# A change to a kernel

A Trainium2 kernel in raw Bass. Each change is traced through the code before it is run; then its result is given, and at the end why.

## The inputs

From the reference program:

~~~python
kernel_name = 'mk_gnn_preln_d1_gnn_r8_3109e3'
_drawn_inputs = setup_inputs
def setup_inputs(seed: int=0):
    np.random.seed(seed)
    _w = jnp.asarray
    def _rec_inputs():
        import jax
        import jax.numpy as jnp
        _gk = jax.random.key(seed)
        x = -0.0003713 + 1 * jax.random.normal(jax.random.fold_in(_gk, 1), (6250, 256), jnp.float32)
        _s = jax.random.randint(jax.random.fold_in(_gk, 2), (100000,), 0, 6250, jnp.int32)
        _d = jax.random.randint(jax.random.fold_in(_gk, 3), (100000,), 0, 6250, jnp.int32)
        _loop = jnp.arange(6250, dtype=jnp.int32)
        src = jnp.concatenate([_s, _d, _loop])
        dst = jnp.concatenate([_d, _s, _loop])
        _o = jnp.argsort(dst, stable=True)
        src = src[_o]
        dst = dst[_o]
        edge_attr_65 = 0.000166551 + 1.00014 * jax.random.normal(jax.random.fold_in(_gk, 11), (206250, 65), jnp.float32)
        return (x, src, dst, edge_attr_65)
    x, src, dst, edge_attr_65 = _rec_inputs()
    def _L0_gnn_setup():
        import jax, jax.numpy as jnp
        import numpy as np
        N_NODES = 6250
        N_EDGES = 100000
        D = 256
        F_EDGE = 64
        LN_EPS = 1e-05
        key = jax.random.key(seed)
        ks = jax.random.split(key, 12)
        s = 0.05
        return {'x': jax.random.normal(ks[0], (N_NODES, D), jnp.float32), 'edge_index': jax.random.randint(ks[1], (2, N_EDGES), 0, N_NODES, jnp.int64), 'edge_attr': jax.random.normal(ks[2], (N_EDGES, F_EDGE + 1), jnp.float32), 'W_e1': jax.random.normal(ks[3], (D, F_EDGE), jnp.float32) * s, 'b_e1': jnp.zeros((D,), jnp.float32), 'W_e2': jax.random.normal(ks[4], (D, D), jnp.float32) * s, 'b_e2': jnp.zeros((D,), jnp.float32), 'W_le': jax.random.normal(ks[5], (D, D), jnp.float32) * s, 'b_le': jnp.zeros((D,), jnp.float32), 'W_g1': jax.random.normal(ks[6], (D, D), jnp.float32) * s, 'b_g1': jnp.zeros((D,), jnp.float32), 'ln_g': jnp.ones((D,), jnp.float32), 'ln_b': jnp.zeros((D,), jnp.float32), 'W_g2': jax.random.normal(ks[7], (D, D), jnp.float32) * s, 'b_g2': jnp.zeros((D,), jnp.float32)}
    _L0_gnn_all = _L0_gnn_setup()
    _L0_gnn_in = {k: v for k, v in _L0_gnn_all.items() if k in ('W_e1', 'b_e1', 'W_e2', 'b_e2', 'W_le', 'b_le', 'W_g1', 'b_g1', 'ln_g', 'ln_b', 'W_g2', 'b_g2')}
    del _L0_gnn_all
    return {'x': x, 'src': src, 'dst': dst, 'edge_attr_65': edge_attr_65, 'L0_gnn_W_e1': _L0_gnn_in['W_e1'], 'L0_gnn_b_e1': _L0_gnn_in['b_e1'], 'L0_gnn_W_e2': _L0_gnn_in['W_e2'], 'L0_gnn_b_e2': _L0_gnn_in['b_e2'], 'L0_gnn_W_le': _L0_gnn_in['W_le'], 'L0_gnn_b_le': _L0_gnn_in['b_le'], 'L0_gnn_W_g1': _L0_gnn_in['W_g1'], 'L0_gnn_b_g1': _L0_gnn_in['b_g1'], 'L0_gnn_ln_g': _L0_gnn_in['ln_g'], 'L0_gnn_ln_b': _L0_gnn_in['ln_b'], 'L0_gnn_W_g2': _L0_gnn_in['W_g2'], 'L0_gnn_b_g2': _L0_gnn_in['b_g2']}
def setup_inputs(seed=0):
    import zlib
    import numpy as np
    out = dict(_drawn_inputs(seed))
    spreads = {'L0_gnn_b_e1': (0.0, 2.0),
     'L0_gnn_b_e2': (0.0, 0.445),
     'L0_gnn_b_le': (0.0, 0.1),
     'L0_gnn_b_g1': (0.0, 2.0),
     'L0_gnn_ln_g': (1.0, 0.2),
     'L0_gnn_ln_b': (0.0, 0.1),
     'L0_gnn_b_g2': (0.0, 0.1)}
    factors = {'edge_attr_65': 4.079, 'L0_gnn_W_e1': 4.893}
    for name, (base, spread) in spreads.items():
        noise = np.random.default_rng([zlib.crc32(name.encode()), seed]).standard_normal(out[name].shape)
        drawn = base * np.exp(spread * noise) if base else spread * noise
        out[name] = jnp.asarray(drawn.astype(out[name].dtype))
    for name, factor in factors.items():
        out[name] = (out[name] * factor).astype(out[name].dtype)
    return out
~~~

## The kernel

This version passes the check below. Parts that the changes do not touch are left out, as marked.

~~~python
import concourse.bass as bass
from concourse import mybir
from contextlib import ExitStack
F32 = mybir.dt.float32
F32R = mybir.dt.float32r
I32 = mybir.dt.int32
ALU = mybir.AluOpType
ACT = mybir.ActivationFunctionType
AX = mybir.AxisListType
N = 6250
E = 206250
D = 256
F = 64
EPS = 1e-05
P = 128
NT = 49
NP = NT * P
LAST = N - (NT - 1) * P
ST = 125
NS = E // ST
TILES = (E + P - 1) // P
FULL = E // P
TAIL = E - FULL * P
UNITS = TILES // 4
GU = 7
# ... lines 26 to 36 stand in the diff
LATE = 8
FIRST = 8
ASIDE = 4
COUNT = 12
OWN = 9
HOLD = 2
NXT = 3
TILE_AFTER = {g: 6 * ((g - 3) // GU) + (g - 3) % GU for g in range(3, GROUPS) if (g - 3) % GU < GU - 1}
NEED = 8
NODE_GROUPS = [(4 * g, min(4, NT - 4 * g)) for g in range((NT + 3) // 4)]
def gnn(nc, x, src, dst, src_m, dst_m, pol_m, pol, first, attrT, attr_m, W_e1T, b_e1, b_e1r, W_e2, b_e2, W_leT, b_le,
        W_g1T, b_g1, ln_g, ln_b, W_g2T, b_g2, out):
    ctx = ExitStack()
    with ctx:
        tables = nc.dram_tensor("gather_table", [NP, D], F32, kind="Internal").ap()
        aggd = nc.dram_tensor("aggregate_table", [NP + P, D], F32, kind="Internal").ap()
        def sb(name, shape, dt=F32, c=ctx):
            return c.enter_context(nc.sbuf_tensor(name, shape, dt))
        def sem(name, c=ctx):
            return c.enter_context(nc.semaphore(name))
        bank = [ctx.enter_context(nc.psum_tensor(f"bank{i}", [P, 512], F32)) for i in range(8)]
        ident = sb("ident", [P, P])
        ones = sb("ones", [P, P])
# ... lines 60 to 66 stand in the diff
        onr = sb("onr", [P, P], F32R)
        eps = sb("eps", [P, 1])
        sidx = sb("sidx", [P, TILES], I32)
        slot = sb("slot", [P, TILES])
        gt = sb("gt", [P, TILES])
        base = sb("base", [P, GROUPS])
        base_i = sb("base_i", [1, GROUPS], I32)
        flag_i = sb("flag_i", [1, 1], I32)
        b1 = sb("b1", [P, 2])
        wc = sb("wc", [P, 2, D])
        c2 = sb("c2", [P, D])
        ble = sb("ble", [P, D])
        lng = sb("lng", [P, 2])
        lnb = sb("lnb", [P, 2])
        wg1 = sb("wg1", [P, 2, D])
        wg2 = sb("wg2", [P, 2, D])
        st = sb("st", [P, NT, 6])
        mv = sb("mv", [P, NT, 2])
        rs = sb("rs", [P, NT])
# ... lines 86 to 93 stand in the diff
            iota_i = sb("iota_i", [P, P], I32, c)
            dst_i = sb("dst_i", [P, TILES], I32, c)
            first_i = sb("first_i", [P, GROUPS], I32, c)
            need_i = sb("need_i", [P, NEED, GU], I32, c)
            need = sb("need", [P, GROUPS], F32, c)
            low2 = sb("low2", [P, 5], F32, c)
            bad = sb("bad", [P, 1], F32, c)
            s_w = sem("s_w", c)
            s_i = sem("s_i", c)
            s_m = sem("s_m", c)
            s_io = sem("s_io", c)
            s_z = sem("s_zp", c)
            s_c = sem("s_c", c)
            s_v = sem("s_v", c)
            s_bad = sem("s_bad", c)
# ... lines 109 to 115 stand in the diff
                (wle[:, :, :], W_leT.rearrange("(k p) n -> p k n", p=P)),
                (bg1[:, :], b_g1[None, :]),
                (lng[:, :], ln_g),
                (lnb[:, :], ln_b),
                (bg2[:, :], b_g2[None, :]),
            ]
            edges = [
                (dst_i[:, 0:FULL], dst_m), (dst_i[0:TAIL, FULL:TILES], dst[FULL * P:E][:, None]),
                (sidx[:, 0:FULL], src_m), (sidx[0:TAIL, FULL:TILES], src[FULL * P:E][:, None]),
                (gt[:, 0:FULL], pol_m), (gt[0:TAIL, FULL:TILES], pol[FULL * P:E][:, None]),
                (first_i[:, :], first[None, :].broadcast_to([P, GROUPS])),
            ]
            def weights(eng):
                for dst_ap, src_ap in loads:
                    eng.dma_start(dst_ap, src_ap).then_inc(s_w, 16)
            def indices(eng):
                eng.wait_ge(s_z, 3)
                for dst_ap, src_ap in edges:
                    eng.dma_start(dst_ap, src_ap).then_inc(s_i, 16)
            def gpsimd(eng):
                eng.memset(dst_i[:, FULL:TILES], 2 * NP).then_inc(s_z, 1)
                eng.memset(sidx[:, FULL:TILES], 0).then_inc(s_z, 1)
                eng.memset(gt[:, FULL:TILES], 0.0).then_inc(s_z, 1)
                eng.memset(ones[:, :], 1.0).then_inc(s_m, 1)
                eng.memset(onr[:, :].bitcast(F32), 1.0).then_inc(s_m, 1)
# ... lines 141 to 151 stand in the diff
                for k in range(2):
                    for m in range(2):
                        eng.matmul(bank[0][:, D * k:D * k + D], we2[:, m, P * k:P * k + P], wle[:, m, :],
                                   start=(m == 0), stop=(m == 1))
                for m in range(2):
                    last = eng.matmul(bank[1][:, 0:D], be2[:, m:m + 1].broadcast_to([P, P]), wle[:, m, :],
                                      start=(m == 0), stop=(m == 1))
# ... lines 159 to 165 stand in the diff
                n[0] += 1
                ins.then_inc(s_v, 1)
                eng.wait_ge(s_v, n[0])
            def vector(eng):
# ... lines 170 to 190 stand in the diff
                yield
            def slots_and_gates(eng):
                w = 4 * GU
                m = FULL // w
                sv = slot[:, 0:m * w].rearrange("p (g k) -> p g k", k=w)
                bv = base[:, 0:m].rearrange("p (g k) -> p g k", k=1).broadcast_to([P, m, w])
                eng.wait_ge(s_i, 16 * len(edges))
                eng.tensor_copy(base[:, :], first_i[:, :])
                link(eng, eng.tensor_copy(slot[:, :], dst_i[:, :]))
                link(eng, eng.tensor_scalar(base[:, :], base[:, :], float(TOP), None, ALU.min))
                yield
                eng.tensor_copy(base_i[:, :], base[0:1, :])
                eng.tensor_tensor(sv, bv, sv, ALU.subtract)
                eng.tensor_scalar(slot[:, m * w:TILES], slot[:, m * w:TILES], -1.0, base[:, m:m + 1],
                                  ALU.mult, ALU.add).then_inc(s_sl, 1)
                yield
                link(eng, eng.tensor_scalar(gt[:, :], gt[:, :], 0.0, 1.0, ALU.max, ALU.min))
                yield
                link(eng, eng.tensor_scalar(gt[:, :], gt[:, :], 0.01, None, ALU.add))
                yield
            def aside(eng):
                eng.memset(low2[:, :], 0.0)
                eng.tensor_copy(need[:, 3:GROUPS], need_i[:, :, :].rearrange("p a b -> p (a b)")[:, 0:GROUPS - 3])
                yield
                link(eng, eng.tensor_copy(g1r[0:1, :], bg1[:, :]))
                eng.tensor_tensor(g1r[32:33, :], bg1[:, :], g1r[0:1, :].bitcast(F32), ALU.subtract)
                yield
                link(eng, eng.tensor_copy(g2r[0:1, :], bg2[:, :]))
                eng.tensor_tensor(g2r[32:33, :], bg2[:, :], g2r[0:1, :].bitcast(F32), ALU.subtract).then_inc(s_gb, 1)
                yield
                eng.tensor_reduce(low2[:, 0:1], slot[:, 0:FULL], axis=AX.X, op=ALU.max)
                yield
                link(eng, eng.tensor_tensor(need[:, 3:GROUPS], base[:, 3:GROUPS], need[:, 3:GROUPS], ALU.subtract))
                eng.tensor_reduce(low2[:, 4:5], need[:, 3:GROUPS], axis=AX.X, op=ALU.min)
                yield
                eng.tensor_reduce(low2[:, 1:2], slot[:, 0:FULL], axis=AX.X, op=ALU.min)
                yield
                eng.tensor_copy(low2[0:TAIL, 2:3], slot[0:TAIL, FULL:TILES])
                link(eng, eng.tensor_copy(low2[0:TAIL, 3:4], slot[0:TAIL, FULL:TILES]))
                yield
                link(eng, eng.tensor_scalar(low2[:, 0:4:2], low2[:, 0:4:2], 0.0, None, ALU.is_gt))
                eng.tensor_scalar(low2[:, 4:5], low2[:, 4:5], 0.0, None, ALU.is_lt)
                link(eng, eng.tensor_scalar(low2[:, 1:4:2], low2[:, 1:4:2], float(1 - P), None, ALU.is_lt))
                eng.tensor_reduce(bad[:, 0:1], low2[:, :], axis=AX.X, op=ALU.max).then_inc(s_bad, 1)
                yield
# ... lines 236 to 238 left out
            return {"weights": weights, "indices": indices, "gpsimd": gpsimd, "fuse": fuse, "count_bad": count_bad,
                    "vector": vector, "edges": slots_and_gates, "aside": aside, "flag": flag, "s_i": s_i, "n_i": 16 * len(edges), "s_w": s_w,
                    "n_w": 16 * len(loads)}
        s_x = [sem(f"s_x{i}") for i in range(len(NODE_GROUPS))]
        def nodes(c, tag, s_o1, s_o, again, cx):
# ... lines 244 to 259 left out
            def loads(eng):
# ... lines 261 to 267 left out
            def stores(eng):
                for g, (t, n) in enumerate(NODE_GROUPS):
                    eng.wait_ge(s_hb, g + 1)
                    eng.dma_start(tables[t * P:(t + n) * P, :].rearrange("(t p) d -> p t d", p=P),
                                  x_sb[:, t:t + n, :]).then_inc(s_o1 if g < FIRST else s_o, 16)
                    yield g
            def vector(eng):
# ... lines 275 to 282 left out
                for s in range(G + 1):
                    if s < G:
                        t, n = NODE_GROUPS[s]
                        eng.wait_ge(s_x[s], 16 * (again + 1))
                        for k in range(t, t + n):
                            last = eng.bn_stats(st[:, k, :], x_sb[:, k, :])
                        last.then_inc(s_st, 1)
                        eng.wait_ge(s_st, s + 1)
                        for k in range(t, t + n):
                            last = eng.bn_aggr(mv[:, k, :], st[:, k, :])
                        last.then_inc(s_ag, 1)
# ... lines 294 to 297 left out
                    yield s
            def scalar(eng):
                def evacuate(g):
                    t, n = NODE_GROUPS[g]
                    eng.wait_ge(s_t, g + 1)
                    for k in range(2):
                        last = eng.copy(aggT[:, k, t * P:(t + n) * P], bank[4 + 2 * (g % 2) + k][:, 0:n * P])
                    last.then_inc(s_e, 1)
                eng.wait_ge(s_id, 3)
                def root(g):
                    t, n = NODE_GROUPS[g]
                    eng.wait_ge(s_ag, g + 1)
                    eng.activation(rs[:, t:t + n], mv[:, t:t + n, 1], ACT.Sqrt, bias=eps[:, 0:1]).then_inc(s_sq, 1)
                root(0)
                for g, (t, n) in enumerate(NODE_GROUPS):
# ... lines 313 to 318 left out
                    for j in range(n):
                        last = eng.activation(h[:, g % 2, j, :], x_sb[:, t + j, :], ACT.Relu,
                                              bias=nb[:, t + j:t + j + 1], scale=rs[:, t + j:t + j + 1])
                    last.then_inc(s_h, 1)
# ... lines 323 to 326 left out
                    yield g
                for g in range(G - HOLD - 1, G):
                    evacuate(g)
            def gpsimd(eng):
# ... lines 331 to 336 left out
                for g, (t, n) in enumerate(NODE_GROUPS):
                    eng.wait_ge(s_h, g + 1)
                    for j in range(n):
                        last = eng.tensor_tensor(x_sb[:, t + j, :], h[:, g % 2, j, :], ble[:, :], ALU.add)
                    last.then_inc(s_hb, 1)
                    yield g
            def tensor(eng):
                eng.wait_ge(s_id, 3)
                for g, (t, n) in enumerate(NODE_GROUPS):
# ... lines 346 to 348 left out
                    for j in range(n):
                        for k in range(2):
                            last = eng.transpose(bank[4 + 2 * (g % 2) + k][:, j * P:j * P + P],
                                                 h[:, g % 2, j, k * P:k * P + P], ident[:, :])
                    last.then_inc(s_t, 1)
                    yield g
            return {"loads": loads, "stores": stores, "vector": vector, "scalar": scalar, "gpsimd": gpsimd,
                    "tensor": tensor, "h": h, "s_e": s_e, "s_hb": s_hb, "s_id": s_id}
        s_oa = sem("s_oa")
        s_o1 = sem("s_o1")
        s_wg = sem("s_wg")
        s_wt = sem("s_wt")
        s_sl = sem("s_sl")
# ... lines 362 to 395 stand in the diff
                b = nodes(c, "b", s_ob, s_ob, 1, c)
                block = c.enter_context(nc.Block())
                @block.sync
                def _(eng):
                    eng.wait_ge(n_o, 16 * NT)
                    b["loads"](eng)
                    for _ in b["stores"](eng):
                        pass
                    eng.wait_ge(s_ob, 16 * len(NODE_GROUPS))
                @block.scalar
                def _(eng):
                    for _ in b["scalar"](eng):
                        pass
                @block.gpsimd
                def _(eng):
                    for _ in b["gpsimd"](eng):
                        pass
                @block.tensor
                def _(eng):
                    for _ in b["tensor"](eng):
                        pass
                @block.vector
                def _(eng):
                    eng.wait_ge(n_o, 16 * NT)
                    for _ in b["vector"](eng):
                        pass
        def edge_path():
            with ExitStack() as c:
                a = setup(c)
                mhl = sb("mhl", [P, 2, 4, 2, D], F32R, c)
                mh = mhl[:, :, :, 0, :]
                ml = mhl[:, :, :, 1, :]
                with ExitStack() as cx:
                    b = nodes(c, "a", s_o1, s_oa, 0, cx)
                hh = sb("hh", [P, 2, 2, 512], F32, c)
                oh = sb("oh", [P, 3, 4, P], F32R, c)
                xt = sb("xt", [P, NXT, D], F32, c)
                sb("apart", [P, D], F32, c)
                agw = sb("agw", [P, 2, D], F32, c)
                hn = sb("hn", [P, 2, D], F32, c)
                rt = sb("rt", [P, 2, 2, P], F32, c)
                hx = sb("hx", [P, NX, 4, D], F32, c)
                r_hx = [sem(f"r_hx{i}", c) for i in range(4 * NX)]
                r_hh = sem("r_hh", c)
                r_l2 = sem("r_l2", c)
                r_sd = sem("r_sd", c)
                r_t = sem("r_t", c)
# ... lines 443 to 460 left out
                LA = [bank[0], bank[1]]
                LB = [bank[2], bank[3], bank[4], bank[5]]
                SG = [bank[6], bank[7]]
                def after(t):
                    return min(GU * (t // 6) + t % 6 + 3, GROUPS - 1)
                def home(t):
                    return LA[0] if t == NT - 1 else SG[after(t) % 2]
# ... lines 468 to 473 left out
                def _(eng):
# ... lines 475 to 479 left out
                        eng.wait_ge(n_y, t + 1)
                        eng.dma_start(out[t * P:t * P + rows(t), :], xt[0:rows(t), t % NXT, :]).then_inc(n_o, 16)
                    b["loads"](eng)
                    a["weights"](eng)
                    load_raw(eng, 0)
                    load_raw(eng, 1)
                    for g in b["stores"](eng):
                        if g == EDGES:
                            a["indices"](eng)
# ... lines 489 to 509 stand in the diff
                                x_load(done + 1)
                            store(done - 1)
                    for t in range(done, NT):
                        if t >= 1 and t + 2 < NT:
                            x_load(t + 2)
                        store(t)
                @block.gpsimd
                def _(eng):
                    a["gpsimd"](eng)
                    for _ in b["gpsimd"](eng):
                        pass
                    eng.wait_ge(a["s_i"], a["n_i"])
                    eng.wait_ge(s_o1, 16 * FIRST)
                    eng.wait_ge(s_oa, 16 * (len(NODE_GROUPS) - FIRST))
                    for u in range(UNITS):
                        if u >= NX and u % NW == 0:
                            eng.wait_ge(r_t, 2 * (u + NW - 1 - NX) + 2)
                        if u >= LEAD:
                            eng.wait_ge(r_l2, 2 * (u - LEAD) + 2)
                        for j in range(4):
                            t = 4 * u + j
                            eng.indirect_dma_start(out=hx[:, u % NX, j, :], out_offset=None, in_=tables,
                                                   in_offset=bass.IndirectOffsetOnAxis(ap=sidx[:, t:t + 1], axis=0)
                                                   ).then_inc(r_hx[t % (4 * NX)], 16)
                @block.scalar
                def _(eng):
                    def hidden_high(u):
                        if u >= 2:
# ... lines 538 to 544 stand in the diff
                            eng.copy(LB[(2 * u + q) % 4][:, :].rearrange("p (j n) -> p j n", j=2),
                                     c2[:, :].rearrange("p (a n) -> p a n", a=1).broadcast_to([P, 2, D])).then_inc(r_sd, 1)
                    def message_high(u, q):
                        if u >= 2:
                            eng.wait_ge(r_sg, u - 1)
                        eng.wait_ge(r_t, 2 * u + q + 1)
                        eng.activation(mh[:, u % 2, 2 * q:2 * q + 2, :],
                                       LB[(2 * u + q) % 4][:, :].rearrange("p (j n) -> p j n", j=2),
                                       ACT.Relu).then_inc(r_mh, 1)
                    def window_out(g):
                        eng.wait_ge(r_sg, min(GU * g + GU, UNITS))
                        if g >= 2:
                            eng.wait_ge(r_tr, g - 1)
                        eng.copy(agw[:, g % 2, :], SG[g % 2][:, 0:D]).then_inc(r_ev, 1)
                    def root(t):
                        eng.wait_ge(n_ag, t + 1)
                        eng.activation(rs[:, t:t + 1], mv[:, t:t + 1, 1], ACT.Sqrt, bias=eps[:, 0:1]).then_inc(n_sq, 1)
                    def lift(t):
                        eng.wait_ge(n_tu, t + 1)
                        if t == 0:
                            eng.wait_ge(a["s_w"], a["n_w"])
                        if t >= 2:
                            eng.wait_ge(n_dn, t - 1)
                        for k in range(2):
                            last = eng.activation(rt[:, t % 2, k, :], home(t)[:, D + k * P:D + k * P + P], ACT.Relu,
                                                  bias=lnb[:, k:k + 1], scale=lng[:, k:k + 1])
                        last.then_inc(n_rt, 1)
# ... lines 572 to 592 stand in the diff
                        message_high(u, 1)
                        if u % GU == 0 and u >= GU:
                            window_out(u // GU - 1)
                        if u % GU == 4 and t is not None:
                            root(t)
                    root(NT - 3)
                    window_out(GROUPS - 1)
                    lift(NT - 3)
                    root(NT - 2)
# ... lines 602 to 605 left out
                def _(eng):
# ... lines 607 to 613 left out
                    def total(u, q):
                        eng.wait_ge(r_l2, 2 * u + q + 1)
                        for j in range(2):
# ... lines 617 to 619 left out
                            last = eng.scalar_tensor_tensor(out=b, in0=b, scalar=gt[:, t:t + 1],
                                                            in1=hx[:, u % NX, 2 * q + j, :],
                                                            op0=ALU.mult, op1=ALU.add)
                        last.then_inc(r_t, 1)
                    def message_low(u):
                        if u >= 2:
                            eng.wait_ge(r_sg, u - 1)
                        for q in range(2):
                            eng.wait_ge(r_mh, 2 * u + q + 1)
                            eng.scalar_tensor_tensor(out=ml[:, u % 2, 2 * q:2 * q + 2, :],
# ... lines 630 to 632 left out
                                                     op0=ALU.max, op1=ALU.subtract).then_inc(r_ml, 1)
# ... lines 634 to 651 left out
                        eng.reciprocal(rs[:, t:t + 1], rs[:, t:t + 1]).then_inc(n_rs, 1)
                    def norm(t):
                        eng.wait_ge(n_rs, t + 1)
                        if t >= 2:
                            eng.wait_ge(n_tu, t - 1)
                        eng.tensor_scalar(hn[:, t % 2, :], home(t)[:, 0:D], mv[:, t, 0:1], rs[:, t:t + 1],
                                          ALU.subtract, ALU.mult).then_inc(n_hn, 1)
                    def finish(t):
                        eng.wait_ge(n_dn, t + 1)
                        eng.wait_ge(n_x[t % NXT], 16 * (t // NXT + 1))
# ... lines 662 to 683 stand in the diff
                        t = TILE_AFTER.get(u // GU - 1)
                        if u % GU == 4 and t is not None:
                            stats(t)
                        if u % GU == 5 and t is not None:
                            norm(t)
                        total(u, 0)
                        if u % GU == 4 and t is not None:
                            moments(t)
                        total(u, 1)
# ... lines 693 to 700 stand in the diff
                            invert(t)
                        if u % GU == 2 and u >= GU:
                            window_add(u // GU - 1)
                        if u >= ASIDE:
                            next(aside, None)
                        if u == COUNT + 1:
                            a["flag"](eng)
                    stats(NT - 3)
                    moments(NT - 3)
                    window_add(GROUPS - 1)
                    invert(NT - 3)
                    norm(NT - 3)
                    for t in (NT - 2, NT - 1):
                        stats(t)
                        moments(t)
                    for t in (NT - 2, NT - 1):
                        invert(t)
                        norm(t)
                    finish(NT - 3)
                    finish(NT - 2)
                    finish(NT - 1)
                @block.tensor
# ... lines 723 to 742 stand in the diff
                            seeded = u >= 2
                            if seeded:
                                eng.wait_ge(r_sd, seeds(u) + q + 1)
                            else:
                                eng.matmul(LB[(2 * u + q) % 4][:, :], onr[:, :], c2w, start=True, stop=False)
                            for j in range(2):
                                o = LB[(2 * u + q) % 4][:, D * j:D * j + D]
                                e0 = (2 * q + j) * P
                                for k in range(2):
                                    last = eng.matmul(o, hh[:, u % 2, k, e0:e0 + P], wc[:, k, :],
                                                      start=False, stop=(j == 1 and k == 1), skip_group_check=seeded)
                            last.then_inc(r_l2, 1)
                    def segment(u):
                        g = u // GU
                        eng.wait_ge(r_ml, 2 * u + 2)
                        if u % GU == 0 and g - 2 in TILE_AFTER:
                            eng.wait_ge(n_y, TILE_AFTER[g - 2] + 1)
                        elif u % GU == 0 and g >= 2:
                            eng.wait_ge(r_ad, g - 1)
                        if u == 2 * GU:
                            eng.wait_ge(s_fl, 1)
                        ends = u % GU == GU - 1 or u == UNITS - 1
                        for j in range(4):
                            for i in range(2):
                                last = eng.matmul(SG[g % 2][:, 0:D], oh[:, u % 3, j, :], mhl[:, u % 2, j, i, :],
                                                  start=(u % GU == 0 and j == 0 and i == 0), stop=(ends and j == 3 and i == 1))
                        last.then_inc(r_sg, 1)
                    def window_turn(g):
                        eng.wait_ge(r_ev, g + 1)
                        for k in range(2):
                            last = eng.transpose(SG[g % 2][:, D + k * P:D + k * P + P], agw[:, g % 2, k * P:k * P + P], ident[:, :])
                        last.then_inc(r_tr, 1)
                    def up(t, k):
# ... lines 776 to 781 left out
                        last = eng.matmul(home(t)[:, 0:D], aggT[:, k, t * P:t * P + P], wg1[:, k, :], start=False, stop=(k == 1))
                        if k == 1:
                            last.then_inc(n_up, 1)
                    def turn(t):
                        eng.wait_ge(n_hn, t + 1)
                        for k in range(2):
                            last = eng.transpose(home(t)[:, D + k * P:D + k * P + P], hn[:, t % 2, k * P:k * P + P], ident[:, :])
                        last.then_inc(n_tu, 1)
                    def down(t, k):
# ... lines 791 to 793 left out
                        last = eng.matmul(home(t)[:, 0:D], rt[:, t % 2, k, :], wg2[:, k, :], start=False, stop=(k == 1))
                        if k == 1:
                            last.then_inc(n_dn, 1)
# ... lines 797 to 801 left out
                    for u in range(UNITS):
                        t = TILE_AFTER.get(u // GU - 1)
                        if u % GU == 0 and u // GU - 2 in TILE_AFTER:
                            down(TILE_AFTER[u // GU - 2], 1)
                        second_layer(u)
                        if u + 2 < UNITS:
# ... lines 808 to 810 left out
                        if u % GU == 1 and u >= GU:
                            window_turn(u // GU - 1)
                        if u % GU == 3 and t is not None:
                            up(t, 0)
                            up(t, 1)
                        if u % GU == 5 and t is not None:
                            turn(t)
                        if u % GU == 6 and t is not None:
# ... lines 819 to 821 left out
                    segment(UNITS - 1)
# ... lines 823 to 834 left out
        def general_path(tag):
            with ExitStack() as c:
                zz = sb(f"zz{tag}", [P, 2, D], F32, c)
                raw = sb(f"raw{tag}", [F, ST], F32, c)
# ... lines 839 to 895 left out
                with nc.Fori(0, NS) as i:
# ... lines 897 to 907 left out
                    with nc.Block() as block:
                        @block.sync
                        def _(eng):
                            e0 = i * ST
                            eng.dma_start(raw[:, :], attrT[1:1 + F, bass.ds(e0, ST)]).then_inc(sl, 16)
                            eng.dma_start(pl[:, :], pol[bass.ds(e0, ST)][:, None]).then_inc(sl, 16)
                            eng.dma_start(si[:, :], src[bass.ds(e0, ST)][:, None]).then_inc(sl, 16)
                            eng.dma_start(di[:, :], dst[bass.ds(e0, ST)][:, None]).then_inc(sl, 16)
                            eng.dma_start(dbi[:, :], dst[bass.ds(e0, ST)][None, :].broadcast_to([ST, ST])).then_inc(sl, 16)
# ... lines 917 to 927 left out
                        def _(eng):
                            eng.wait_ge(sl, 80)
                            for k in range(2):
                                last = eng.matmul(bank[k][:, 0:ST], w1[0:F, k * P:k * P + P], raw[:, :], start=True, stop=True)
                            last.then_inc(s_l1, 1)
                            eng.wait_ge(s_hid, 1)
                            for k in range(2):
                                eng.matmul(bank[2][0:ST, 0:D], hid[:, k, :], wc[:, k, :], start=(k == 0), stop=False)
# ... lines 936 to 939 left out
                        def _(eng):
                            eng.wait_ge(s_l1, 1)
                            for k in range(2):
                                last = eng.activation(hid[:, k, :], bank[k][:, 0:ST], ACT.Relu, bias=b1[:, k:k + 1])
                            last.then_inc(s_hid, 1)
                        @block.vector
                        def _(eng):
                            n = [0]
                            def link(ins):
                                n[0] += 1
                                ins.then_inc(s_v, 1)
                                eng.wait_ge(s_v, n[0])
                            eng.wait_ge(sl, 80)
                            link(eng.tensor_scalar(gate[:, :], pl[:, :], 0.0, 1.0, ALU.max, ALU.min))
                            link(eng.tensor_scalar(gate[:, :], gate[:, :], 0.01, None, ALU.add))
                            link(eng.tensor_copy(df[:, :], di[:, :]))
                            link(eng.tensor_copy(dbf[:, :], dbi[:, :]))
                            link(eng.tensor_scalar(eq[:, :], dbf[:, :], df[:, 0:1], None, ALU.is_equal))
                            link(eng.tensor_tensor(lm[:, :], eq[:, :], low[0:ST, 0:ST], ALU.mult))
                            link(eng.tensor_reduce(cnt[:, :], lm[:, :], axis=AX.X, op=ALU.max))
                            link(eng.tensor_tensor(dl[:, :], tr[0:ST, :], df[:, :], ALU.subtract))
                            link(eng.tensor_tensor(dup[:, :], dl[:, :], cnt[:, :], ALU.mult))
                            link(eng.tensor_tensor(tf[:, :], dup[:, :], df[:, :], ALU.add))
                            link(eng.tensor_copy(ti[:, :], tf[:, :]))
                            eng.wait_ge(s_l2, 1)
                            eng.wait_ge(sg, 16)
                            link(eng.scalar_tensor_tensor(out=msg[:, :], in0=bank[2][0:ST, 0:D], scalar=gate[:, 0:1],
# ... lines 967 to 974 left out
                with nc.Block() as block:
# ... lines 976 to 982 left out
                    def _(eng):
                        for t in range(NT):
# ... lines 985 to 987 left out
                            for k in range(2):
                                last = eng.transpose(bank[t % 2][:, k * P:k * P + P], ag[:, t % 2, k * P:k * P + P], ident[:, :])
                            last.then_inc(s_at, 1)
# ... lines 991 to 997 left out
        def node_update():
            with ExitStack() as c:
# ... lines 1000 to 1027 left out
                def _(eng):
                    for t in range(NT):
# ... lines 1030 to 1038 left out
                        for k in range(2):
                            last = eng.transpose(bank[1][:, k * P:k * P + P], hn[:, k * P:k * P + P], ident[:, :])
                        last.then_inc(u_tu, 1)
# ... lines 1042 to 1048 left out
                def _(eng):
                    for t in range(NT):
                        eng.wait_ge(u_ag, t + 1)
                        eng.activation(rs[:, t:t + 1], mv[:, t:t + 1, 1], ACT.Sqrt, bias=eps[:, 0:1]).then_inc(u_sq, 1)
# ... lines 1053 to 1055 left out
                        for k in range(2):
                            last = eng.activation(rt[:, k, :], bank[1][:, k * P:k * P + P], ACT.Relu,
                                                  bias=lnb[:, k:k + 1], scale=lng[:, k:k + 1])
                        last.then_inc(u_rt, 1)
                @block.vector
                def _(eng):
                    for t in range(NT):
# ... lines 1063 to 1072 left out
                        eng.tensor_scalar(hn[:, :], bank[0][:, 0:D], mv[:, t, 0:1], rs[:, t:t + 1],
                                          ALU.subtract, ALU.mult).then_inc(u_hn, 1)
# ... lines 1075 to 1082 left out
        with early:
# ... lines 1084 to 1087 left out
            general_path("b")
            node_update()
        stored()
def kernel(**inputs):
    import numpy as _np
    import concourse.bacc as _bacc
    from concourse import mybir as _mybir
    from concourse.bass_utils import run_bass_kernel_spmd as _run
    w = {k: _np.asarray(v) for k, v in inputs.items()}
# ... lines 1097 to 1103 stand in the diff
        ("pol_m", w["edge_attr_65"][:FULL * P, 0].reshape(FULL, P).T), ("pol", w["edge_attr_65"][:, 0]),
        ("first", w["dst"][::GE]),
        ("attrT", _np.ascontiguousarray(w["edge_attr_65"].T)), ("attr_m", attr_m),
        ("W_e1T", _np.ascontiguousarray(w[p + "W_e1"].T)), ("b_e1", w[p + "b_e1"].reshape(2, P).T), ("b_e1r", w[p + "b_e1"]),
        ("W_e2", w[p + "W_e2"]), ("b_e2", w[p + "b_e2"].reshape(2, P).T),
        ("W_leT", _np.ascontiguousarray(w[p + "W_le"].T)), ("b_le", w[p + "b_le"]),
        ("W_g1T", _np.ascontiguousarray(w[p + "W_g1"].T)), ("b_g1", w[p + "b_g1"]),
        ("ln_g", w[p + "ln_g"].reshape(2, P).T), ("ln_b", w[p + "ln_b"].reshape(2, P).T),
        ("W_g2T", _np.ascontiguousarray(w[p + "W_g2"].T)), ("b_g2", w[p + "b_g2"]),
# ... lines 1113 to 1123 left out
~~~

## The check

Each version is built for the chip and then run in the instruction-level simulator with its race detector on. The run must end, and the outputs must be finite and agree with the reference within bounds. A version can fail by a data race, a semaphore race, a deadlock, NaN or inf, wrong values, a read of memory that it has not written, or a refusal by the build. The simulator fills memory that was never written with NaN and refuses most reads of bytes that still belong to an earlier tile.

## Change 1, to the kernel above

~~~diff
--- before.py
+++ after.py
@@ -26,11 +26,10 @@
 GROUPS = (UNITS + GU - 1) // GU
 GE = GU * 4 * P
 TOP = NP - P
-NR = 6
+NR = 8
 NX = 4
 NW = 1
 LEAD = 3
-NM = 4
 FUSE = 7
 SPLIT = 9
 EDGES = 1
@@ -60,7 +59,6 @@
         iota = sb("iota", [P, P])
         aggT = sb("aggT", [P, 2, NP])
         w1 = sb("w1", [P, D])
-        w1r = sb("w1r", [P, 2, D], F32R)
         c2r = sb("c2r", [P, D], F32R)
         g1r = sb("g1r", [P, D], F32R)
         g2r = sb("g2r", [P, D], F32R)
@@ -86,8 +84,6 @@
         def setup(c):
             we2 = sb("we2", [P, 2, D], F32, c)
             wle = sb("wle", [P, 2, D], F32, c)
-            btmp = sb("btmp", [P, D], F32, c)
-            btmr = sb("btmr", [P, D], F32R, c)
             bg1 = sb("bg1", [1, D], F32, c)
             bg2 = sb("bg2", [1, D], F32, c)
             be2 = sb("be2", [P, 2], F32, c)
@@ -109,7 +105,6 @@
             s_f = sem("s_f", c)
             loads = [
                 (w1[0:F, :], W_e1T), (w1[F:P, :], W_e1T),
-                (btmp[0:1, :], b_e1r[None, :]), (btmp[32:33, :], b_e1r[None, :]),
                 (b1[:, :], b_e1),
                 (we2[:, :, :], W_e2.rearrange("(k p) n -> p k n", p=P)),
                 (be2[:, :], b_e2),
@@ -141,11 +136,10 @@
                 eng.memset(c2r[:, :].bitcast(F32), 0.0).then_inc(s_m, 1)
                 eng.memset(g1r[:, :].bitcast(F32), 0.0).then_inc(s_m, 1)
                 eng.memset(g2r[:, :].bitcast(F32), 0.0).then_inc(s_m, 1)
-                eng.memset(w1r[:, 1, :].bitcast(F32), 0.0).then_inc(s_m, 1)
                 eng.iota(iota_i[:, :], pattern=[[1, P]], base=0, channel_multiplier=0).then_inc(s_io, 1)
                 eng.iota(need_i[:, :, :], pattern=[[6 * P, NEED], [P, GU]], base=0, channel_multiplier=0).then_inc(s_io, 1)
                 eng.wait_ge(s_z, 3)
-                eng.wait_ge(s_m, 6)
+                eng.wait_ge(s_m, 5)
                 eng.wait_ge(s_io, 2)
             def fuse(eng):
                 eng.wait_ge(s_w, 16 * len(loads))
@@ -159,7 +153,7 @@
                 last.then_inc(s_c, 1)
             def count_bad(eng):
                 eng.wait_ge(s_bad, 1)
-                eng.wait_ge(s_m, 6)
+                eng.wait_ge(s_m, 5)
                 eng.matmul(bank[6][0:1, D:D + 1], bad[:, 0:1], ones[:, 0:1], start=True, stop=True).then_inc(s_f, 1)
             n = [0]
             def link(eng, ins):
@@ -170,21 +164,13 @@
                 eng.wait_ge(s_io, 2)
                 eng.tensor_scalar(iota[:, :], iota_i[:, :], -1.0, None, ALU.mult)
                 yield
-                eng.wait_ge(s_w, 16 * len(loads))
-                eng.wait_ge(s_m, 6)
-                eng.tensor_copy(w1r[0:F, 0, :], w1[0:F, :])
-                eng.tensor_copy(w1r[F:P, 1, :], w1[F:P, :])
-                eng.tensor_copy(w1r[0:1, 1, :], btmp[0:1, :])
-                link(eng, eng.tensor_copy(btmr[32:33, :], btmp[32:33, :]))
-                yield
-                eng.tensor_tensor(w1r[F:P, 0, :], w1[F:P, :], w1r[F:P, 1, :].bitcast(F32), ALU.subtract)
-                eng.tensor_tensor(w1r[32:33, 1, :], btmp[32:33, :], btmr[32:33, :].bitcast(F32),
-                                  ALU.subtract).then_inc(s_wt, 1)
+                yield
                 yield
                 eng.wait_ge(s_c, 1)
                 eng.tensor_copy(wc[:, :, :], bank[0][:, :].rearrange("p (k n) -> p k n", k=2))
                 link(eng, eng.tensor_copy(c2[:, :], bank[1][:, 0:D]))
                 yield
+                eng.wait_ge(s_m, 5)
                 link(eng, eng.tensor_copy(c2r[0:1, :], c2[0:1, :]))
                 eng.tensor_tensor(c2r[32:33, :], c2[0:1, :], c2r[0:1, :].bitcast(F32),
                                   ALU.subtract).then_inc(s_wt, 1)
@@ -362,34 +348,14 @@
         s_gb = sem("s_gb")
         s_fl = sem("s_fl")
         r_load = [sem(f"r_load{i}") for i in range(NR)]
-        r_one = sem("r_one")
-        r_rh = sem("r_rh")
-        r_rl = sem("r_rl")
         r_l1 = sem("r_l1")
         n_o = sem("n_o")
         early = ExitStack()
-        raw = sb("raw", [P, NR, 512], F32, early)
-        rhi = sb("rhi", [P, NM, 512], F32R, early)
-        rlo = sb("rlo", [P, NM, 512], F32R, early)
-        def part(u):
-            return raw[:, u % NR, :]
+        raw = sb("raw", [P, NR, 256], F32, early)
         def loaded(eng, u):
-            eng.wait_ge(r_load[u % NR], 32 * (u // NR + 1))
-        def load_half(eng, u, r):
-            eng.dma_start(raw[r:r + F, u % NR, :], attr_m[u, :, :]).then_inc(r_load[u % NR], 16)
+            eng.wait_ge(r_load[u % NR], 16 * (u // NR + 1))
         def load_raw(eng, u):
-            load_half(eng, u, 0)
-            load_half(eng, u, F)
-        def raw_high(eng, u):
-            loaded(eng, u)
-            if u >= NM:
-                eng.wait_ge(r_l1, 2 * (u - NM) + 2)
-            eng.copy(rhi[:, u % NM, :], part(u)).then_inc(r_rh, 1)
-        def raw_low(eng, u):
-            loaded(eng, u)
-            eng.wait_ge(r_rh, u + 1)
-            eng.tensor_tensor(rlo[F:P, u % NM, :], part(u)[F:P], rhi[F:P, u % NM, :].bitcast(F32),
-                              ALU.subtract).then_inc(r_rl, 1)
+            eng.dma_start(raw[:, u % NR, :], attr_m[u, :, :]).then_inc(r_load[u % NR], 16)
         def nodes_again():
             with ExitStack() as c:
                 s_ob = sem("s_ob", c)
@@ -489,21 +455,18 @@
                         if g == LATE:
                             load_raw(eng, 2)
                             load_raw(eng, 3)
-                    load_raw(eng, 4)
-                    load_raw(eng, 5)
+                    for u in range(4, NR):
+                        load_raw(eng, u)
                     eng.dma_start(wg1[:, :, :], W_g1T.rearrange("(k p) n -> p k n", p=P)).then_inc(s_wg, 16)
                     eng.dma_start(wg2[:, :, :], W_g2T.rearrange("(k p) n -> p k n", p=P)).then_inc(s_wg, 16)
                     eng.wait_ge(s_o1, 16 * FIRST)
                     for t in range(NXT):
                         x_load(t)
-                    place = {GU * g + 24: t for g, t in TILE_AFTER.items()}
+                    place = {GU * g + 27: t for g, t in TILE_AFTER.items()}
                     done = 0
                     for n in range(NR, UNITS):
-                        eng.wait_ge(r_rl, n - NR + 1)
-                        load_half(eng, n, 0)
-                        if n > NR + 3:
-                            eng.wait_ge(r_t, 2 * (n - NR - 2) + 1)
-                        load_half(eng, n, F)
+                        eng.wait_ge(r_l1, 2 * (n - NR) + 2)
+                        load_raw(eng, n)
                         if n in place:
                             done = place[n] + 1
                             if done >= 2:
@@ -538,7 +501,7 @@
                             eng.wait_ge(r_l2, 2 * (u - 2) + 2)
                         for k in range(2):
                             eng.wait_ge(r_l1, 2 * u + k + 1)
-                            eng.activation(hh[:, u % 2, k, :], LA[k][:, :], ACT.Relu).then_inc(r_hh, 1)
+                            eng.activation(hh[:, u % 2, k, :], LA[k][:, :], ACT.Relu, bias=b1[:, k:k + 1]).then_inc(r_hh, 1)
                     def seed(u):
                         eng.wait_ge(r_ml, 2 * (u - 2) + 2)
                         for q in range(2):
@@ -572,21 +535,17 @@
                     eng.wait_ge(b["s_id"], 1)
                     eng.activation(rs[:, NT - 1:NT], eps[:, :], ACT.Sqrt)
                     for g in b["scalar"](eng):
-                        if g == SPLIT:
-                            for u in range(2):
-                                raw_high(eng, u)
+                        pass
+                    eng.wait_ge(a["s_w"], a["n_w"])
                     eng.wait_ge(s_o1, 16 * FIRST)
                     hidden_high(0)
-                    raw_high(eng, 2)
-                    eng.wait_ge(s_wt, 2)
+                    eng.wait_ge(s_wt, 1)
                     for u in range(UNITS):
                         if u + 1 < UNITS:
                             hidden_high(u + 1)
                         t = TILE_AFTER.get(u // GU - 1)
                         if u % GU == 6 and t is not None:
                             lift(t)
-                        if u + 3 < UNITS:
-                            raw_high(eng, u + 3)
                         if 1 <= u < UNITS - 1:
                             seed(u + 1)
                         message_high(u, 0)
@@ -662,22 +621,18 @@
                         r = rows(t)
                         eng.tensor_tensor(xt[0:r, t % NXT, :], home(t)[0:r, 0:D], xt[0:r, t % NXT, :],
                                           ALU.add).then_inc(n_y, 1)
-                    eng.memset(rlo[0:F, :, :].bitcast(F32), 1.0).then_inc(r_one, 1)
                     own = a["vector"](eng)
                     for step in b["vector"](eng):
                         if OWN <= step < OWN + 3:
                             next(own)
                     for _ in own:
                         pass
-                    raw_low(eng, 0)
-                    raw_low(eng, 1)
                     own = a["edges"](eng)
                     next(own)
                     next(own)
                     aside = a["aside"](eng)
                     for _ in own:
                         pass
-                    raw_low(eng, 2)
                     eng.wait_ge(s_sl, 1)
                     onehot(0)
                     for u in range(UNITS):
@@ -693,8 +648,6 @@
                         if u % GU == 0 and u // GU - 2 in TILE_AFTER:
                             finish(TILE_AFTER[u // GU - 2])
                         message_low(u)
-                        if u + 3 < UNITS:
-                            raw_low(eng, u + 3)
                         if u + 1 < UNITS:
                             onehot(u + 1)
                         if u % GU == 4 and t is not None:
@@ -723,20 +676,20 @@
                 def _(eng):
                     c2w = c2r[:, :].rearrange("p (a n) -> p a n", a=1).broadcast_to([P, 2, D])
                     def first_layer(u):
-                        eng.wait_ge(r_rl, u + 1)
                         if u == 0:
-                            eng.wait_ge(r_one, 1)
                             eng.wait_ge(s_wt, 1)
-                        for k in range(2):
-                            if u >= 1:
-                                eng.wait_ge(r_hh, 2 * (u - 1) + k + 1)
-                            eng.matmul(LA[k][:, :], w1r[:, 0, k * P:k * P + P], rhi[:, u % NM, :], start=True, stop=False)
-                            eng.matmul(LA[k][:, :], w1r[:, 1, k * P:k * P + P], rlo[:, u % NM, :],
-                                       start=False, stop=True).then_inc(r_l1, 1)
+                        loaded(eng, u)
+                        if u >= 1:
+                            eng.wait_ge(r_hh, 2 * (u - 1) + 2)
+                        for i in range(4):
+                            h = i % 2
+                            k = (1 - h) if i < 2 else h
+                            last = eng.matmul(LA[k][:, D * h:D * h + D], w1[F * h:F * h + F, k * P:k * P + P],
+                                              raw[F * h:F * h + F, u % NR, :], start=True, stop=True)
+                            if i >= 2:
+                                last.then_inc(r_l1, 1)
                     def second_layer(u):
                         eng.wait_ge(r_hh, 2 * u + 2)
-                        if u == 0:
-                            eng.wait_ge(s_wt, 2)
                         if u == 1:
                             eng.wait_ge(b["s_e"], len(NODE_GROUPS))
                         for q in range(2):
@@ -1097,7 +1050,7 @@
     p = "L0_gnn_"
     wide = _np.zeros((F, UNITS * 512), _np.float32)
     wide[:, :E] = w["edge_attr_65"][:, 1:].T
-    attr_m = wide.reshape(F, UNITS, 512).transpose(1, 0, 2)
+    attr_m = wide.reshape(F, UNITS, 2, 256).transpose(1, 2, 0, 3).reshape(UNITS, P, 256)
     data = [
         ("x", w["x"]), ("src", w["src"]), ("dst", w["dst"]),
         ("src_m", w["src"][:FULL * P].reshape(FULL, P).T), ("dst_m", w["dst"][:FULL * P].reshape(FULL, P).T),
~~~

### Trace

**1. Hunks in order.**
- Constants: `NR` 6→8, `NM` dropped.
- `w1r`, `btmp`, `btmr` go, with two `b_e1r` loads and one memset. The `s_m` waits go 6→5.
- `vector` setup loses the `w1r` work and its `s_wt` increment. A blank `yield` and a later `s_m` wait come in.
- `raw` becomes [128, 8, 256]. `rhi`, `rlo`, `r_one`, `r_rh`, `r_rl`, `raw_high` and `raw_low` go. There is one DMA per unit (16 per round).
- Sync: refills wait on `r_l1`, the `r_t` wait goes, and `place` moves +24→+27.
- Scalar: a `b1` bias is added, `s_w` is awaited, `s_wt` 2→1, and `raw_high` is removed.
- Vector block: the `rlo` memset and every `raw_low` are removed.
- Tensor: `first_layer` becomes four fp32 matmuls of 64 rows into halves of `LA[k]` (banks 0 and 1).
- Host: `attr_m` gets shape [UNITS, 128, 256].

**2. Are the numbers in the right places?** The reshape gives row 64h+f, column e, holding feature f of edge 256h+e in the unit. The matmul with `w1[F * h:F * h + F, ...]` writes `LA[k][:, D*h:D*h+D]`, so column 256h+e is that edge. Both halves of `w1` hold W_e1T. K=64 matches on both operands, each starting at partition 0 or 64, and N=256 fits half a bank. The bias now enters as `b1[:, k:k+1]`, ordered by the scalar wait on `a["n_w"]`. Padding columns are zero on the host. The arithmetic holds.

**3. `has_written` and `r_l1`.** The four matmuls are (h0,k1), (h1,k0), (h0,k0), (h1,k1). Each is a whole group, so a second `start=True` in a bank clears only bits and no sum is lost. Increments fall on i=2 (2u+1) and i=3 (2u+2). Bank 0 is complete after i=1 and i=2, bank 1 after i=0 and i=3. The Trainium skill's TensorE page says matmuls complete in program order, so each value covers both halves. Rewriting waits for `r_hh` 2(u-1)+2, after both reads.

**4. Do neighbouring row tiles share a bank in flight?** i=1 uses rows 64–127 and i=2 rows 0–63, both into bank 0 on all quadrants, with no wait between. i=2 needs the row group that i=0 holds, and i=0 started just before i=1. The Trainium skill's PSUM page says writes from different row tiles to one bank at once collide, and that software must keep them apart. Nothing printed keeps i=1 wholly before i=2. This stays open as a secondary risk.

**5. Ring of `raw`.** Units 0–7 fill slots 0–7. n=8 waits `r_l1` ≥ 2, so unit 0 has been read. n=200 waits ≥ 386, unit 192. n=402 (UNITS = 403) waits ≥ 790, unit 394. `loaded` waits 16·(u//8+1), and each slot's next increment follows the tensor wait through `r_l1`. No semaphore race arises.

**6. Can sync hang on `place`?** For group g, n=7g+27 requires first_layer(7g+19), issued in tensor iteration 7g+17. `store` then waits for tile t finished at vector iteration 7g+14, which is earlier. The x tile fetched there is t+2, needed at 7g+28 or later. The last placed g is 53 (n=398, t=43), and the trailing loop starts at 44. Progress is possible.

**7. `s_m`, `s_wt`, generator steps.** Five memsets remain: `ones`, `onr`, `c2r`, `g1r`, `g2r`. The vector waits for 5 before writing `c2r` and, later, `g1r`. `s_wt` now reaches 1 only after `c2r`, `wc` and `c2`, and `first_layer(0)` waits for it before any second layer. The yields are still iota, blank, blank before `s_c`, so three `next(own)` calls stop at the same place. `bg1` is covered through `s_c`, since `fuse` waited for `s_w`.

**8. Which waits left with `raw_low`?** Before, `raw_low(2)` stood just ahead of `onehot(0)` and waited `r_rh` ≥ 3. The third increment came from `raw_high(2)` on the scalar queue, after `eng.wait_ge(s_o1, 16 * FIRST)`. So the vector's `onehot(0)` followed the first eight stores of the node table. That chain is gone.

**9. Does `oh` need it?** `nodes(c, "a", ..., cx)` allocates from `cx`, which closes before `hh`, `oh`, `xt`, `agw`, `hn`, `rt`, `hx` are allocated, so these reuse its bytes. `hh` is 8192 B and `oh` is 3·4·128·4 = 6144 B, at 8192–14336 from the start. If `x_sb` (1024 B per tile, 49 tiles) leads, `oh` lies on tiles 8–13, groups 2 and 3. Its allocation line is left out, but FIRST=8 groups cover 32768 B. Sync before `x_load`, scalar before `hidden_high(0)` and gpsimd before `hx` all wait on `s_o1`, which fits that layout.

**10. Is another order left for the vector?** `s_i` counts index DMAs issued at store group 1, before stores 2 and 3, so it says nothing of their reads. `s_sl` is the vector's own. `s_c` follows tensor and scalar work, not store completion. `s_x` counts loads. `s_wt` is only incremented by the vector. No printed vector wait on `s_o1` or `s_oa` precedes `onehot(0)`. The body of `onehot` is left out. On the printed lines, the DMA read of `x_sb` and the write of `oh` are unordered.

**11. Later buffers.** Vector writes to `hn` come after `n_rs` and scalar work, hence after `s_o1`. `onehot(1)` also follows scalar progress through `message_low(0)`. Only `onehot(0)` is exposed.

**12. Weighing.** Values, ring, counts and progress hold. The lost `r_rh` chain would be met first, as a write over SBUF that stores may still be reading. The row-tile bank overlap ranks second and falls in the same class. A data race is forecast, with doubt resting on the unseen `onehot` lines.

Verdict before the run: it fails with a data race (chance of passing: 35 in 100).

### Result

The version failed with a data race.

~~~text
PsumBankConflict: PSUM bank conflict (core 0): PE WRITE(bank0) and the earlier PE WRITE(bank0) both use PSUM bank 0, partitions 0-31, and nothing orders them: the earlier instruction is PE instruction #106 and engine PE is only synchronized with PE instructions through #94. PSUM collision: two Tensor Engine matmuls from different row tiles (stationary operands at SBUF partitions 64 and 0, tiling mode 64x128) write the same PSUM bank quadrant (partitions 0-127 and 0-127) without ordering. The PE array runs different row tiles of one tiling mode concurrently; on trn2 this is NRT error 1004 (PSUM_COLLISION) at 4 or more fp32 columns per matmul and silently wrong sums at 1-2 columns.
Prior Instruction I-21801 :  PE Matmult out=[dt.float32@bank0_set+256:[[512, 128], [1, 256]]] in=[dt.float32@raw_set+131072:[[2048, 64], [1, 256]], dt.float32@w1_set+16384:[[256, 64], [1, 128]]] start_tensor_calc=True stop_tensor_calc=True tile_size=(64, 128) tile_position=(64, 0) 
Current Instruction I-21802 :  PE Matmult out=[dt.float32@bank0_set:[[512, 128], [1, 256]]] in=[dt.float32@raw_set:[[2048, 64], [1, 256]], dt.float32@w1_set:[[256, 64], [1, 128]]] start_tensor_calc=True stop_tensor_calc=True tile_size=(64, 128) tile_position=(0, 0)  update:S[r_l1]++1
~~~

## Trying a fix

Step 4 found it: I-21801 (rows 64) and I-21802 (rows 0) are i=1 and i=2, both writing bank0. Giving each row tile its own bank supplies separation without waits; `hidden_high` must follow. Step 8's lost order before `onehot(0)` is restored too, by an `s_o1` wait.

~~~diff
--- before.py
+++ after.py
@@ -500,7 +500,10 @@
                         if u >= 2:
                             eng.wait_ge(r_l2, 2 * (u - 2) + 2)
-                        for k in range(2):
-                            eng.wait_ge(r_l1, 2 * u + k + 1)
-                            eng.activation(hh[:, u % 2, k, :], LA[k][:, :], ACT.Relu, bias=b1[:, k:k + 1]).then_inc(r_hh, 1)
+                        for h in range(2):
+                            eng.wait_ge(r_l1, 2 * u + h + 1)
+                            for k in range(2):
+                                last = eng.activation(hh[:, u % 2, k, D * h:D * h + D], LA[h][:, D * k:D * k + D],
+                                                      ACT.Relu, bias=b1[:, k:k + 1])
+                            last.then_inc(r_hh, 1)
                     def seed(u):
                         eng.wait_ge(r_ml, 2 * (u - 2) + 2)
@@ -635,4 +638,5 @@
                         pass
                     eng.wait_ge(s_sl, 1)
+                    eng.wait_ge(s_o1, 16 * FIRST)
                     onehot(0)
                     for u in range(UNITS):
@@ -684,6 +688,6 @@
                         for i in range(4):
                             h = i % 2
-                            k = (1 - h) if i < 2 else h
-                            last = eng.matmul(LA[k][:, D * h:D * h + D], w1[F * h:F * h + F, k * P:k * P + P],
+                            k = i // 2
+                            last = eng.matmul(LA[h][:, D * k:D * k + D], w1[F * h:F * h + F, k * P:k * P + P],
                                               raw[F * h:F * h + F, u % NR, :], start=True, stop=True)
                             if i >= 2:
~~~

Rows 0–63 now write only bank 0 and rows 64–127 only bank 1. `r_l1` still rises after i=2 and i=3, when each bank is complete, and `r_hh` still gains two per unit. The hidden columns keep their edge order. The added `s_o1` wait needs only the first eight stores, so it closes no cycle. The remaining risk is a second race or a wait in a left-out line that relied on the removed work. Chance of passing: 77 in 100.

The patched version passed the check.

The pass confirms that a bank for each row tile removes the conflict in `bank0`, without a wait; the patched version was not run on a chip. The cost is four activations per unit in `hidden_high`, where two stood. A wait before i=2 on the completion of i=1 would also order the pair; that was not tried. The `s_o1` wait was not tested alone, so a need for it is not proven; it only delays `onehot(0)` until eight stores have landed.

## Why change 1 failed

The deciding rule is on the Trainium skill's PSUM page and in the message: different row tiles may not write one bank and quadrant at once, and software must order them. Different columns do not help. Before the change, full 128-row stationary operands made a single row tile, so queue order was enough.

A chip could fail here if the two writes overlap: for such writes that page gives error 1004 at four or more columns, and these matmuls have 256. This kernel was not run on a chip.

The trace in hindsight. The forecast was right about the class of failure. Its first-ranked cause was not the reported one. Step 4 found the exact pair and the rule.

Step 12 is false in "The lost `r_rh` chain would be met first": the check stopped at the bank 0 pair. The result settles step 4's open doubt. Step 4 leaves out a second pair of the same kind: i=0 (rows 0–63) and i=3 (rows 64–127) both write bank 1, with no wait between. The patch parts that pair too.

The `oh` race of steps 8 to 10 is neither confirmed nor refuted. It rests on left-out lines: step 9 guesses that `x_sb` leads, and step 10 lacks `onehot`'s body. The patched version adds `eng.wait_ge(s_o1, 16 * FIRST)` before `onehot(0)`, which orders the write of `oh` after those stores, so the pass says nothing of whether the race was there.

The recounts of 790, n=398 with t=43, and tiles 8–13 under step 9's guessed layout hold.

To carry over. When a matmul is split over row tiles, list row tile, output bank and output quadrants for each matmul in issue order, and check that no quadrant of a bank is written from two row tiles of one tiling mode without a wait or an explicit drain between, even at disjoint columns.
